# A change to a kernel

A Trainium2 kernel in raw Bass. Each change is traced through the code before it is run; then its result is given, and at the end why.

## The inputs

From the reference program:

~~~python
kernel_name = 'mk_seq_postln_d1_jaxref_r8_c759ae'
_drawn_inputs = setup_inputs
def setup_inputs(seed: int=0):
    np.random.seed(seed)
    _w = jnp.asarray
    def _L0_attn_setup():
        import jax, jax.numpy as jnp
        import numpy as np
        D_MODEL = 128
        N_HEADS = 16
        WINDOW = 32
        SEQ = 512
        BATCH = 1
        NEG_INF = -1e+30
        key = jax.random.key(seed)
        ks = jax.random.split(key, 5)
        scale = 0.02
        inp = {'x': jax.random.normal(ks[0], (BATCH, SEQ, D_MODEL), jnp.float32)}
        for i, name in enumerate(['Wq', 'Wk', 'Wv', 'Wo']):
            inp[name] = jax.random.normal(ks[1 + i], (D_MODEL, D_MODEL), jnp.float32) * scale
        for name in ['bq', 'bk', 'bv', 'bo']:
            inp[name] = jnp.zeros((D_MODEL,), jnp.float32)
        return inp
    _L0_attn_in = _L0_attn_setup()
    def _L0_ffn_setup():
        import jax, jax.numpy as jnp
        import numpy as np
        B, S, D, E, F, TOP_K = (4, 256, 128, 8, 512, 2)
        key = jax.random.key(seed)
        k0, k1, k2, k3 = jax.random.split(key, 4)
        init = lambda k, shape, fan: (jax.random.normal(k, shape, jnp.float32) / np.sqrt(fan)).astype(jnp.float32)
        return {'x': jax.random.normal(k0, (B, S, D), jnp.float32), 'gate_w': init(k1, (D, E), D), 'w1': init(k2, (E, D, F), D), 'b1': jnp.zeros((E, F), jnp.float32), 'w2': init(k3, (E, F, D), F), 'b2': jnp.zeros((E, D), jnp.float32)}
    _L0_ffn_in = _L0_ffn_setup()
    _d = {'L0_attn_x': _L0_attn_in['x'], 'L0_attn_Wq': _L0_attn_in['Wq'], 'L0_attn_bq': _L0_attn_in['bq'], 'L0_attn_Wk': _L0_attn_in['Wk'], 'L0_attn_bk': _L0_attn_in['bk'], 'L0_attn_Wv': _L0_attn_in['Wv'], 'L0_attn_bv': _L0_attn_in['bv'], 'L0_attn_Wo': _L0_attn_in['Wo'], 'L0_attn_bo': _L0_attn_in['bo'], 'L0_ffn_gate_w': _L0_ffn_in['gate_w'], 'L0_ffn_w1': _L0_ffn_in['w1'], 'L0_ffn_b1': _L0_ffn_in['b1'], 'L0_ffn_w2': _L0_ffn_in['w2'], 'L0_ffn_b2': _L0_ffn_in['b2']}
    _x0 = _d['L0_attn_x']
    _d['L0_attn_x'] = jax.random.normal(jax.random.fold_in(jax.random.key(seed), 1), (32, 256, 128), dtype=_x0.dtype)
    del _x0
    return _d
def setup_inputs(seed=0):
    import zlib
    import numpy as np
    out = dict(_drawn_inputs(seed))
    spreads = {'L0_attn_bq': (0.0, 0.8),
     'L0_attn_bk': (0.0, 0.8),
     'L0_attn_bv': (0.0, 0.1),
     'L0_attn_bo': (0.0, 0.1),
     'L0_ffn_b1': (0.0, 0.1),
     'L0_ffn_b2': (0.0, 0.1)}
    factors = {'L0_attn_Wq': 7.801, 'L0_attn_Wk': 7.443}
    for name, (base, spread) in spreads.items():
        noise = np.random.default_rng([zlib.crc32(name.encode()), seed]).standard_normal(out[name].shape)
        drawn = base * np.exp(spread * noise) if base else spread * noise
        out[name] = jnp.asarray(drawn.astype(out[name].dtype))
    for name, factor in factors.items():
        out[name] = (out[name] * factor).astype(out[name].dtype)
    return out
~~~

## The kernel

This version passes the check below. Parts that the changes do not touch are left out, as marked.

~~~python
import numpy as np
import concourse.bass as bass
from concourse import mybir
from contextlib import ExitStack
U32, I32 = mybir.dt.uint32, mybir.dt.int32
FP32, FP16, BF16 = mybir.dt.float32, mybir.dt.float16, mybir.dt.bfloat16
ALU = mybir.AluOpType
ACT = mybir.ActivationFunctionType
AX = mybir.AxisListType
P = 128
B, S, D = 32, 256, 128
H, HD, WINDOW = 16, 8, 32
TILES = B * S // P
TPB = S // P
NJ = P // WINDOW
KEYS = 2 * WINDOW
HALF = H // 2
UP = 64.0
SCORE_SCALE = float(HD) ** -0.5 / (UP * UP)
NEG = -1e30
EPS = 1e-5
QT = 4
QUADS = TILES // QT
QS = QT * P
GH, GL = 4, 4
KC = 3 * GL * HD
VW = HD + 1
VC = 2 * 4 * VW
OC = 2 * VW
BODY, FILL = 4, 3
FIRST, LAST = -QT, TILES + 7
BATCH_SIZES = [8] * 5 + [4] * 4 + [2] * 2 + [1] * 4
BATCH_START = [sum(BATCH_SIZES[:k]) for k in range(len(BATCH_SIZES))]
BATCHES = list(zip(BATCH_START, BATCH_SIZES))
BIG = 1e30
ZEROED = 5
NE, F, TOPK = 8, 512, 2
TOKENS = B * S
NT = 256
NH = NT // P
FC = F // P
REGION = TOKENS + NT
SLOTS = TOKENS * TOPK // NT + NE - 1
ROW = 132
YW = D + NE
C_ID, C_E1 = 128, 129
NOWHERE = float((1 << 20) // TOKENS)
WUP = 256.0
BUP = 128.0
CH = 4
W_B1, W_B2, W_ALL = 4 * F, 4 * F + 2 * FC, 4 * F + 2 * FC + D
WBUFS, XBUFS, DBUFS, ZROWS = 4, 3, 4, 3
CHUNKS = TILES // CH
ZBUFS, YBUFS, MBUFS, ZA = 4, 3, 3, 2
T_TOK, T_BASE, T_REV, T_SLOT = 0, TILES, TILES + NE, TILES + 2 * NE
TAB_W = T_SLOT + 2 * SLOTS
def view(ap, dims, offset=0):
    return bass.AP(tensor=ap.tensor, offset=ap.offset + offset, ap=[ap.ap[0]] + dims)
def reach(eng, sem, n):
    if not isinstance(n, int) or n > 0:
        eng.wait_ge(sem, n)
def fixed(eng, v):
    return v if isinstance(v, int) else eng.snap(v)
def live(t):
    return 0 <= t < TILES
def ready(k):
    t0, size = BATCHES[k]
    return t0 + size + 2
def ranked(k):
    return ready(k) + (2 if BATCHES[k][1] > 4 else 1)
def build(nc, x, xT_in_dram, wq, wk, wv, wo, bq, bk, bv, bo, gate_w, w1, b1, w2, b2, c_ident, c_seen, c_mask, c_tri, c_tab, out):
    xt_dram = x.rearrange("b (t p) d -> p (b t) d", p=P)
    out_t = out.rearrange("b (t p) d -> p (b t) d", p=P)
    ctx = ExitStack()
    with ctx:
        def sb(name, shape, dt=FP32):
            return ctx.enter_context(nc.sbuf_tensor(name, shape, dt))
        def sem(name):
            return ctx.enter_context(nc.semaphore(name))
        stage = sb("stage", [P, 448])
        tab = sb("tab", [P, TAB_W])
        tri = sb("tri", [P, P], BF16)
        ones16 = sb("ones16", [P, P], BF16)
        ident = sb("ident", [P, P])
        ident16 = sb("ident16", [P, P], BF16)
        seen = sb("seen", [P, 2, P], BF16)
        mask = sb("mask", [P, HALF, KEYS], BF16)
        Wq, Wk, Wv = (sb(n, [P, D]) for n in ("Wq", "Wk", "Wv"))
        Wox = sb("Wox", [P, YW])
        Wg = sb("Wg", [P, NE])
        Wgc = sb("Wgc", [P, NE])
        mean_w = sb("mean_w", [P, P])
        qb = sb("qb", [P, 1])
# ... lines 94 to 99 left out
        Y = sb("Y", [P, TILES, YW])
        xT = sb("xT", [P, 3, QS])
        q_nat = sb("q_nat", [P, 2, 2, QS], FP16)
        k_nat = sb("k_nat", [P, 2, 2, QS], FP16)
        Q4 = sb("Q4", [P, 2, GH, QS], FP16)
        VB = sb("VB", [P, 2, 2, QT * NJ, VC])
        KM_WORDS = 2 * H * (WINDOW + QS) // 2
        area = sb("area", [P, KM_WORDS])
        KM = area[:, :].bitcast(FP16).rearrange("p (b g l c) -> p b l g c", b=2, g=GH, l=GL)
        taken = [0]
        def late(words, pattern, dt=FP32, **sizes):
            a = area[:, taken[0]:taken[0] + words]
            taken[0] += words
            return (a if dt == FP32 else a.bitcast(dt)).rearrange(pattern, **sizes)
        E = sb("E", [P, 2, H * KEYS])
        PT = sb("PT", [P, 2, 2, NJ, P])
# ... lines 116 to 127 left out
        same = sb("same", [P, 8, NE])
# ... lines 129 to 134 left out
        where = sb("where", [P, 8, NE])
# ... lines 136 to 166 left out
        G = late(2 * FC * NT, "p (b c t) -> p b c t", b=2, c=FC)
# ... lines 168 to 184 left out
        pS = ctx.enter_context(nc.psum_tensor("pS", [P, 2, 512], FP32))
        pT = ctx.enter_context(nc.psum_tensor("pT", [P, 2, 512], FP32))
        pO = ctx.enter_context(nc.psum_tensor("pO", [P, 2, 512], FP32))
        pC = ctx.enter_context(nc.psum_tensor("pC", [P, 512], FP32))
        pM = ctx.enter_context(nc.psum_tensor("pM", [P, 512], FP32))
        m_out = pM[:, 0:YW]
        m_rank = pM[:, 256:256 + 8 * NE]
        xs = nc.dram_tensor("xs", (NE * REGION + NT, ROW), FP32, kind="Internal").ap()
        zs = nc.dram_tensor("zs", (TOPK * TOKENS, D), FP32, kind="Internal").ap()
        proj_in = sem("proj_in")
        consts_in = sem("consts_in")
        xT_in = [sem(f"xT_in_{n}") for n in range(3)]
        y_in = [sem(f"y_in_{n}") for n in range(3)]
        km_zero = sem("km_zero")
        zeroed = sem("zeroed")
        pad_zero = sem("pad_zero")
        vb_zero = sem("vb_zero")
        b2_zero = sem("b2_zero")
        proj_scaled = sem("proj_scaled")
        tables_cast = sem("tables_cast")
# ... lines 205 to 216 left out
        km_in = [sem("km_in_even"), sem("km_in_odd")]
        q4_in = [sem("q4_in_even"), sem("q4_in_odd")]
        vb_ones = sem("vb_ones")
# ... lines 220 to 286 left out
        def in_steps(s):
            return not isinstance(s, int) or 0 <= s < SLOTS
        def in_chunks(c):
            return not isinstance(c, int) or 0 <= c < CHUNKS
        def by_twos(eng, step, total):
            for i in range(FILL):
                for u in range(2):
                    step(i, u)
            with eng.Fori(FILL, total // 2) as i:
                for u in range(2):
                    step(i, u)
            for u in range(2):
                step(total // 2, u)
            step(total // 2 + 1, 0)
        def expert_steps(step):
            for s in range(SLOTS + 3):
                step(s)
        def total(c):
            return (pS, pT)[c % 4 // 2][:, c % 2, :]
        @block.sync
        def _(sp):
            def load_x(g):
                if 0 <= g < QUADS:
                    reach(sp, proj_full, QT * (g - 2))
                    sp.dma_start(xT[:, g % 3, :], xT_in_dram[:, g * QS:(g + 1) * QS]).then_inc(xT_in[g % 3], 16)
                    sp.dma_start(Y[:, g * QT:(g + 1) * QT, 0:D], xt_dram[:, g * QT:(g + 1) * QT, :]).then_inc(y_in[g % 3], 16)
            for w, d in ((Wk, wk), (Wq, wq)):
                sp.dma_start(w[:, :], d).then_inc(proj_in, 16)
            for w, d in ((kb, bk), (qb, bq)):
                sp.dma_start(w[:, :], d.rearrange("(a b) -> a b", b=1)).then_inc(proj_in, 16)
            load_x(0)
            sp.dma_start(ident[:, :], c_ident).then_inc(consts_in, 16)
            sp.dma_start(stage[:, 0:256], c_seen).then_inc(consts_in, 16)
            sp.dma_start(stage[:, 256:320], c_mask).then_inc(consts_in, 16)
            sp.dma_start(stage[:, 320:448], c_tri).then_inc(consts_in, 16)
            sp.dma_start(Wv[:, :], wv).then_inc(consts_in, 16)
            sp.dma_start(Wox[:, 0:D], wo).then_inc(consts_in, 16)
            sp.dma_start(Wg[:, :], gate_w).then_inc(consts_in, 16)
            sp.dma_start(tab[:, :], c_tab).then_inc(consts_in, 16)
            for w, d in ((vb_col, bv), (bo_col, bo)):
                sp.dma_start(w[:, :], d.rearrange("(a b) -> a b", b=1)).then_inc(consts_in, 16)
            sp.dma_start(bo_row[:, :], bo.rearrange("(a b) -> a b", a=1)).then_inc(consts_in, 16)
            def spread_k(g):
                if 0 <= g < QUADS:
                    reach(sp, k_split, g + 1)
                    reach(sp, scores_full, 2 * QT * (g - 1))
                    for part, have in enumerate((0, 0, 1)):
                        for l in range(GL):
                            r = part * GL * HD + l * HD
                            sp.dma_start(KM[r:r + HD, g % 2, l, :, WINDOW:],
                                         k_nat[l * GL * HD:(l + 1) * GL * HD, g % 2, have, :]).then_inc(km_in[g % 2], 16)
            def spread_q(g):
                if 0 <= g < QUADS:
                    reach(sp, q_split, g + 1)
                    reach(sp, scores_full, 2 * QT * (g - 1))
                    for part, have in enumerate((0, 1, 0)):
                        r = part * GL * HD
                        sp.dma_start(Q4[r:r + GL * HD, g % 2, :, :], q_nat[:, g % 2, have, :]).then_inc(q4_in[g % 2], 16)
            sp.wait_ge(zeroed, ZEROED)
            sp.wait_ge(km_zero, 2)
            spread_k(0)
            spread_q(0)
            load_x(1)
            sp.dma_start(b1_all, b1).then_inc(w_in, 16)
            sp.wait_ge(b2_zero, 2)
            for row in (0, 32):
                sp.dma_start(b2raw[row:row + 1, :, :], b2.rearrange("(a e) d -> a e d", a=1)).then_inc(b2_in, 16)
            sp.dma_start(xs[NE * REGION:NE * REGION + NT, :].rearrange("(n p) c -> p n c", p=P), padrow[:, :, :]).then_inc(tail_out, 16)
            for g in range(QUADS):
# ... lines 356 to 373 left out
            def load_rows(s):
                if in_steps(s):
                    row = sp.value_load(start_i[0:1, s:s + 1], min_val=0, max_val=NE * REGION)
                    reach(sp, dstf_done, s - XBUFS + 1)
                    sp.dma_start(xg[:, s % XBUFS, :, :], xs[bass.ds(row, NT), :].rearrange("(n p) c -> p n c", p=P)).then_inc(xg_in[s % XBUFS], 16)
            def load_weights(s):
                if in_steps(s):
                    e = sp.value_load(expert_i[0:1, s:s + 1], min_val=0, max_val=NE - 1)
                    reach(sp, z_full, s - WBUFS + 1)
                    sp.dma_start(wbuf32[:, s % WBUFS, :], wall_words[:, bass.ds(e, 1), :].rearrange("p a c -> p (a c)")).then_inc(wb_in[s % WBUFS], 16)
# ... lines 384 to 392 left out
            def load_chunk(c):
                if in_chunks(c):
                    reach(sp, sum_full, c - ZBUFS + 1)
                    sp.dma_start(zin[:, c % ZBUFS, :, :, :], zs_t[:, :, c * CH:(c + 1) * CH, :]).then_inc(z_in[c % ZBUFS], 16)
            def store_chunk(c):
                if in_chunks(c):
                    reach(sp, yout_done, c + 1)
                    sp.dma_start(out_t[:, c * CH:(c + 1) * CH, :], yout[:, c % YBUFS, :, :]).then_inc(yout_out[c % YBUFS], 16)
# ... lines 401 to 408 left out
        def _(pool):
            pool.memset(wup[:, :], WUP).then_inc(zeroed, 1)
            pool.memset(ones_row[:, :], 1.0).then_inc(zeroed, 1)
            pool.memset(neg_half[:, :], -0.5).then_inc(zeroed, 1)
            pool.memset(eps[:, :], EPS).then_inc(zeroed, 1)
            pool.memset(padrow[:, :, :], 0.0).then_inc(pad_zero, 1)
            pool.wait_ge(pad_zero, 1)
            pool.memset(padrow[:, :, C_ID:C_ID + 1], NOWHERE).then_inc(zeroed, 1)
            pool.memset(VB[:, :, :, :, :], 0.0).then_inc(vb_zero, 1)
            pool.wait_ge(vb_zero, 1)
            for b in range(2):
                pool.memset(view(VB[64 * b:64 * b + 64, 0, b, 0, :], [[2 * QT * NJ * VC, 2], [VW, QT * NJ * 8]], HD), 1.0).then_inc(vb_ones, 1)
                pool.wait_ge(vb_ones, b + 1)
            pool.memset(area[:, KM_WORDS // 2:], 0.0).then_inc(km_zero, 1)
            pool.memset(b2h, 0.0).then_inc(b2_zero, 1)
            pool.memset(b2raw[:, :, :], 0.0).then_inc(b2_zero, 1)
            pool.wait_ge(bias_done, 1)
            def split_weights(e, n):
                k = 2 * e + n
                raw = wall_words[:, e, n * F:(n + 1) * F]
                up = w_up32[:, k % 2, :]
                hi, lo = (wall[:, e, (2 * n + m) * F:(2 * n + m + 1) * F] for m in range(2))
                nc.gpsimd.tensor_tensor(up, raw, view(wup[:, :], [[0, F]]), ALU.mult).then_inc(w_up, 1)
                reach(pool, w_up, k + 1)
                nc.gpsimd.tensor_copy(hi, up).then_inc(w_hi, 1)
                reach(pool, w_hi, k + 1)
                nc.gpsimd.tensor_tensor(lo, up, hi, ALU.subtract).then_inc(w_lo, 1)
            def add_bias(g):
                reach(pool, y_in[g % 3], 16 * (g // 3 + 1))
                nc.gpsimd.tensor_tensor(Y[:, g * QT:(g + 1) * QT, 0:D], Y[:, g * QT:(g + 1) * QT, 0:D], view(bias[:, 0:D], [[0, QT], [1, D]]),
                                        ALU.add).then_inc(y_bias, 1)
            def root_of(k):
                t0, size = BATCHES[k]
                reach(pool, mv_done, t0 + size)
                nc.gpsimd.tensor_tensor(var_eps[:, k % 2, 0:size], mv[:, t0:t0 + size, 1], view(eps[:, :], [[0, size]]), ALU.add).then_inc(var_done, 1)
                reach(pool, var_done, k + 1)
                nc.gpsimd.tensor_tensor(rstd[:, t0:t0 + size], var_eps[:, k % 2, 0:size], view(neg_half[:, :], [[0, size]]), ALU.pow).then_inc(rstd_done, 1)
            def dispatch(t, k, s):
                reach(pool, pos_done, k + 1)
                reach(pool, y_done, t + 1)
                for c in range(TOPK):
                    if live(s):
                        reach(pool, scores_full, 2 * s + c + 1)
                    nc.gpsimd.indirect_dma_start(xs, bass.IndirectOffsetOnAxis(ap=pos[:, c, t:t + 1], axis=0),
                                                 Y[:, t, 0:ROW], None).then_inc(rows_out[t % BODY], 16)
# ... lines 454 to 467 left out
            def scatter(j):
                if in_steps(j):
                    u, v = j % DBUFS, j % ZROWS
                    reach(pool, dst_done, j + 1)
                    reach(pool, z_done, j + 1)
                    for n in range(NH):
                        nc.gpsimd.indirect_dma_start(zs, bass.IndirectOffsetOnAxis(ap=dst[:, u, n:n + 1], axis=0), zrow[:, v, n, :], None,
                                                     bounds_check=TOPK * TOKENS - 1, oob_is_err=False).then_inc(zs_out[v], 16)
            expert_steps(scatter)
            for c in range(CHUNKS + 1):
# ... lines 478 to 483 left out
                if in_chunks(g):
                    reach(pool, var2_done, g + 1)
                    reach(pool, yout_done, g - MBUFS + 1)
                    nc.gpsimd.tensor_tensor(rstd2[:, g % MBUFS, :], var2[:, g % MBUFS, :], view(neg_half[:, :], [[0, CH]]), ALU.pow).then_inc(rstd2_done, 1)
        @block.scalar
        def _(act):
            act.wait_ge(proj_in, 16 * 4)
            for w in (Wk[:, :], kb[:, :], Wq[:, :], qb[:, :]):
                nc.scalar.mul(w, w, UP).then_inc(proj_scaled, 1)
            def split_of(s):
                g, part = s // QT + 1, s % QT
                if not 0 <= g < QUADS:
                    return
                p = g % 2
                if part == 0:
                    reach(act, k_full, g + 1)
                    reach(act, km_in[p], 16 * 3 * GL * (g // 2))
                    nc.scalar.activation(k_nat[:, p, 0, :], pC[:, :], ACT.Identity, bias=kb[:, :]).then_inc(k_hi, 1)
                elif part == 1:
                    reach(act, q_full, g + 1)
                    reach(act, q4_in[p], 16 * 3 * (g // 2))
                    nc.scalar.activation(q_nat[:, p, 0, :], pC[:, :], ACT.Identity, bias=qb[:, :]).then_inc(q_hi, 1)
                else:
                    n = 2 * (part - 2)
                    reach(act, v_full, 2 * g + part - 1)
                    act.wait_ge(vb_ones, 2)
                    reach(act, pv_full, 2 * QT * (g - 1))
                    for b in range(2):
# ... lines 512 to 514 left out
            def setup():
                act.wait_ge(setup_mm, 2)
                nc.scalar.copy(E[:, 0, 0:P], pO[:, 0, 0:P]).then_inc(setup_rd, 1)
                act.wait_ge(setup_mm, 3)
                nc.scalar.copy(Wox[:, D:YW], pO[:, 1, 0:NE]).then_inc(setup_rd, 1)
                act.wait_ge(setup_mm, 4)
                nc.scalar.copy(bias[:, :], pT[:, 0, 0:YW]).then_inc(bias_done, 1)
            def probs(t):
                if live(t):
                    for a in range(2):
                        reach(act, probsT_full, 2 * t + a + 1)
                        reach(act, pv_full, 2 * (t - 1))
                        nc.scalar.copy(PT[:, t % 2, a, :, :].rearrange("p j q -> p (j q)"), pT[:, a, :]).then_inc(probsT_done, 1)
            def exps(t, a):
                if live(t):
                    reach(act, shifted, 2 * t + a + 1)
                    reach(act, probsT_full, 2 * (t - 1))
                    nc.scalar.activation(E[:, t % 2, a * 512:(a + 1) * 512], pS[:, a, :], ACT.Exp, scale=SCORE_SCALE).then_inc(exp_done, 1)
# ... lines 533 to 542 left out
            def expert(s):
# ... lines 544 to 553 left out
                if in_steps(g):
# ... lines 555 to 557 left out
                    for half in range(2):
                        reach(act, h_full, 2 * g + half + 1)
                        for k in range(2):
                            c = 2 * half + k
                            last = nc.scalar.activation(G[:, w, c, :], bank[:, half, k * NT:(k + 1) * NT], ACT.Gelu, scale=1 / (UP * WUP),
                                                        bias=b1_now[:, g % WBUFS, c:c + 1])
                    last.then_inc(gelu_done, 1)
            expert_steps(expert)
            for c in range(CHUNKS + 2):
                if in_chunks(c):
                    u = c % ZBUFS
                    reach(act, z_in[u], 16 * (c // ZBUFS + 1))
                    for n in range(ZA):
                        last = nc.scalar.activation(zin[:, u, 0, n, :], zin[:, u, 0, n, :], ACT.Identity, scale=wts[:, c * CH + n, 0:1])
                    last.then_inc(z0a_done, 1)
                g = c - 2
                if in_chunks(g):
# ... lines 575 to 577 left out
                    for n in range(CH):
                        last = nc.scalar.activation(yout[:, w, n, :], total(g)[:, n * D:(n + 1) * D], ACT.Identity,
                                                    scale=rstd2[:, v, n:n + 1], bias=nmr2[:, v, n:n + 1])
                    last.then_inc(yout_done, 1)
        @block.vector
        def _(dve):
            nc.vector.memset(area[:, 0:KM_WORDS // 2], 0.0).then_inc(km_zero, 1)
            nc.vector.memset(mean_w[:, :], 1.0 / D).then_inc(tables_cast, 1)
            nc.vector.memset(ones_f[:, :], 1.0)
            nc.vector.memset(ones16[:, :], 1.0).then_inc(tables_cast, 1)
            nc.vector.memset(carry[:, :, :], 0.0).then_inc(tables_cast, 1)
            dve.wait_ge(consts_in, 16 * 11)
            nc.vector.tensor_copy(ident16[:, :], ident[:, :]).then_inc(tables_cast, 1)
            nc.vector.tensor_copy(seen[:, :, :], stage[:, 0:256]).then_inc(tables_cast, 1)
            nc.vector.tensor_copy(mask[:, :, :], view(stage[:, 256:320], [[0, HALF], [1, KEYS]])).then_inc(tables_cast, 1)
            nc.vector.tensor_copy(tri[:, :], stage[:, 320:448]).then_inc(tables_cast, 1)
            def centre():
                dve.wait_ge(setup_mm, 1)
                nc.vector.tensor_tensor(Wgc[:, :], Wg[:, :], pM[:, 0:NE], ALU.subtract).then_inc(setup_rd, 1)
                dve.wait_ge(bias_done, 1)
                nc.vector.tensor_copy(Y[:, :, D:YW], view(bias[:, D:YW], [[0, TILES], [1, NE]])).then_inc(y_bias, 1)
            def biases():
                dve.wait_ge(b2_zero, 2)
                dve.wait_ge(b2_in, 32)
                nc.vector.memset(ones2[:, :], UP * WUP / BUP)
                nc.vector.tensor_scalar(b2h[0:64, :, :], b2raw[:, :, :], BUP, None, ALU.mult).then_inc(b2_done, 1)
                dve.wait_ge(b2_done, 1)
                nc.vector.scalar_tensor_tensor(out=b2h[32:64, :, :], in0=b2raw[32:64, :, :], scalar=BUP, in1=b2h[32:64, :, :],
                                               op0=ALU.mult, op1=ALU.subtract).then_inc(b2_done, 1)
            routes = [0]
            def chained(ins):
                routes[0] += 1
                ins.then_inc(route, 1)
                dve.wait_ge(route, routes[0])
            def residual(t):
                if live(t):
                    reach(dve, y_bias, t // QT + 2)
                    reach(dve, proj_full, t + 1)
                    nc.vector.tensor_tensor(Y[:, t, :], m_out, Y[:, t, :], ALU.add).then_inc(r1_done, 1)
            def row_max(t, a):
                if live(t):
                    reach(dve, scores_full, 2 * t + a + 1)
                    with nc.allow_low_precision(reason="a shift that numerator and denominator share"):
                        nc.vector.tensor_reduce(out=nmax[:, t % 2, a * HALF:(a + 1) * HALF], in_=pS[:, a, :].rearrange("p (h k) -> p h k", k=KEYS),
                                                axis=AX.X, op=ALU.max, negate=True).then_inc(nmax_done, 1)
            def inverse(t):
                if live(t):
                    reach(dve, pv_full, 2 * (t + 1))
                    nc.vector.reciprocal(rec[:, t % 2, :], view(pO[:, t % 2, :], [[VW, 4 * NJ]], HD)).then_inc(rec_done, 1)
            def normalise(t):
                if live(t):
                    reach(dve, rec_done, t + 1)
                    nc.vector.tensor_tensor(O2[:, t % 2, :, :, :].rearrange("p a j (b d) -> p (a j b) d", d=HD),
                                            view(pO[:, t % 2, :], [[VW, 4 * NJ], [1, HD]]),
                                            view(rec[:, t % 2, :], [[1, 4 * NJ], [0, HD]]), ALU.mult).then_inc(norm_done, 1)
            def turn(t):
                if live(t):
                    reach(dve, norm_done, t + 1)
                    reach(dve, proj_full, t - 1)
                    nc.vector.transpose(attnT[:, t % 2, :], O2[:, t % 2, :, :, :].rearrange("p a j c -> p j a c")).then_inc(attnT_done, 1)
# ... lines 638 to 650 left out
            def spread(t):
                if live(t):
                    reach(dve, r1_done, t + 1)
                    nc.vector.bn_stats(stats[:, t % 2, :], Y[:, t, 0:D]).then_inc(stats_done, 1)
            def moments(t):
                if live(t):
                    reach(dve, stats_done, t + 1)
                    nc.vector.bn_aggr(mv[:, t, :], stats[:, t % 2, :]).then_inc(mv_done, 1)
            def layer_norm(t, k):
                reach(dve, rstd_done, k + 1)
                nc.vector.tensor_scalar(Y[:, t, 0:D], Y[:, t, 0:D], mv[:, t, 0:1], rstd[:, t:t + 1], ALU.subtract, ALU.mult).then_inc(y_done, 1)
            def first_choice(k):
                t0, size = BATCHES[k]
                logit = Y[:, t0:t0 + size, D:YW]
                rev = view(tab[:, T_REV:T_REV + NE], [[0, size], [1, NE]])
                over = lambda column: view(column, [[1, size], [0, NE]])
                chained(nc.vector.tensor_reduce(out=vals[:, 0, t0:t0 + size], in_=logit, axis=AX.X, op=ALU.max))
                chained(nc.vector.tensor_tensor(same[:, 0:size, :], logit, over(vals[:, 0, t0:t0 + size]), ALU.is_equal))
                chained(nc.vector.tensor_tensor(mark[:, 0:size, :], same[:, 0:size, :], rev, ALU.mult))
                chained(nc.vector.tensor_reduce(out=idx[:, 0, 0:size], in_=mark[:, 0:size, :], axis=AX.X, op=ALU.max))
                chained(nc.vector.tensor_tensor(hot[:, 0, 0:size, :], rev, over(idx[:, 0, 0:size]), ALU.is_equal))
                chained(nc.vector.scalar_tensor_tensor(out=rest[:, 0:size, :], in0=hot[:, 0, 0:size, :], scalar=-BIG, in1=logit,
                                                       op0=ALU.mult, op1=ALU.add))
# ... lines 674 to 691 left out
            def positions(k):
                t0, size = BATCHES[k]
                reach(dve, rank_full, k + 1)
                nc.vector.tensor_tensor(where[:, 0:size, :], m_rank[:, 0:size * NE].rearrange("p (t e) -> p t e", e=NE),
                                        view(tab[:, T_BASE:T_BASE + NE], [[0, size], [1, NE]]), ALU.add).then_inc(rank_read, 1)
                dve.wait_ge(rank_read, k + 1)
                chained(nc.vector.tensor_tensor(picked[:, :, 0:size, :], hot[:, :, 0:size, :], view(where[:, 0, :], [[0, TOPK], [NE, size], [1, NE]]), ALU.mult))
                with nc.allow_low_precision(reason="whole numbers below 2 ** 24"):
                    nc.vector.tensor_reduce(out=pos[:, :, t0:t0 + size], in_=picked[:, :, 0:size, :], axis=AX.X, op=ALU.add).then_inc(pos_done, 1)
# ... lines 701 to 733 left out
            def then(ins):
                made[0] += 1
                ins.then_inc(table, 1)
                dve.wait_ge(table, made[0])
# ... lines 738 to 814 left out
        def _(pe):
            def projections(s):
# ... lines 817 to 820 left out
                if part == 0:
                    reach(pe, xT_in[g % 3], 16 * (g // 3 + 1))
                    reach(pe, proj_scaled, 4)
                    reach(pe, v_done, 2 * g)
                    nc.tensor.matmul(pC[:, :], Wk[:, :], x_at, start=True, stop=True).then_inc(k_full, 1)
                elif part == 1:
                    reach(pe, k_split, g + 1)
                    nc.tensor.matmul(pC[:, :], Wq[:, :], x_at, start=True, stop=True).then_inc(q_full, 1)
                else:
                    n = 2 * (part - 2)
                    reach(pe, consts_in, 16 * 11)
                    reach(pe, q_split, g + 1)
                    reach(pe, v_done, 2 * g + part - 2)
                    for m in range(2 * NJ):
                        c = n * P + m * WINDOW
                        for b in range(2):
                            for half in range(1 if c else 2):
                                rows = slice(64 * b, 64 * b + 64) if c else slice(64 * b + 32 * half, 64 * b + 32 * half + 32)
                                keys = x_at[:, c - WINDOW:c + WINDOW] if c else x_at[:, 0:WINDOW]
                                last = nc.tensor.matmul(pC[rows, m * 64:(m + 1) * 64], keys, Wv[:, b * 64:(b + 1) * 64],
                                                        start=True, stop=True, skip_group_check=True)
                    last.then_inc(v_full, 1)
            def setup():
                pe.wait_ge(tables_cast, 7)
                pe.wait_ge(zeroed, ZEROED)
                nc.tensor.matmul(pM[:, 0:NE], mean_w[:, :], Wg[:, :], start=True, stop=True).then_inc(setup_mm, 1)
                nc.tensor.transpose(pO[:, 0, 0:P], Wox[:, 0:D], ident[:, :]).then_inc(setup_mm, 1)
                pe.wait_ge(setup_rd, 2)
                nc.tensor.matmul(pO[:, 1, 0:NE], E[:, 0, 0:P], Wgc[:, :], start=True, stop=True).then_inc(setup_mm, 1)
                pe.wait_ge(setup_rd, 3)
                nc.tensor.matmul(pT[:, 0, 0:YW], view(vb_col[:, :], [[0, P]]), Wox[:, :], start=True, stop=False, skip_group_check=True)
                nc.tensor.matmul(pT[:, 0, 0:D], ones_row[:, :], bo_row[:, :], start=False, stop=True, skip_group_check=True)
                nc.tensor.matmul(pT[:, 0, D:YW], view(bo_col[:, :], [[0, P]]), Wgc[:, :], start=False, stop=True, skip_group_check=True).then_inc(setup_mm, 1)
                pe.wait_ge(bias_done, 1)
            def scores(t, a):
                if live(t):
                    g, first = t // QT, t % 2
                    reach(pe, km_in[g % 2], 16 * 3 * GL * (g // 2 + 1))
                    reach(pe, q4_in[g % 2], 16 * 3 * (g // 2 + 1))
                    reach(pe, exp_done, 2 * (t - 1) + a + 1)
                    nc.tensor.matmul(pS[:, a, :], seen[:, first, :], mask[:, :, :], start=True, stop=False, skip_group_check=True)
                    for half in range(2):
                        gh = 2 * a + half
                        for j in range(NJ):
                            c = (t % QT) * P + j * WINDOW
                            last = nc.tensor.matmul(pS[32 * j:32 * j + 32, a, half * GL * KEYS:(half + 1) * GL * KEYS], Q4[0:KC, g % 2, gh, c:c + WINDOW],
                                                    KM[0:KC, g % 2, :, gh, c:c + KEYS], start=False, stop=True, skip_group_check=True)
                    last.then_inc(scores_full, 1)
            def turn_probs(t, a):
                if live(t):
                    reach(pe, exp_done, 2 * t + a + 1)
                    reach(pe, probsT_done, 2 * (t - 1) + a + 1)
                    for hp in range(4):
                        k = 4 * a + hp
                        last = nc.tensor.transpose(view(pT[:, a, :], [[P, NJ], [1, WINDOW]], hp * WINDOW), E[:, t % 2, k * P:(k + 1) * P], ident[:, :])
                    last.then_inc(probsT_full, 1)
            def shift(t, a):
                if live(t):
                    reach(pe, nmax_done, 2 * t + a + 1)
                    nc.tensor.matmul(pS[:, a, :], ident16[:, :], view(nmax[:, t % 2, a * HALF:(a + 1) * HALF], [[1, HALF], [0, KEYS]]),
                                     start=False, stop=True, skip_group_check=True).then_inc(shifted, 1)
            def weigh(t, a):
                if live(t):
                    g = t // QT
                    reach(pe, probsT_done, 2 * t + a + 1)
                    reach(pe, norm_done, t - 1)
                    reach(pe, v_done, 2 * (g + 1))
                    for j in range(NJ):
                        for hp in range(4):
                            values = view(VB[:, g % 2, 0, (t % QT) * NJ + j, :], [[NJ * QT * VC, 2], [1, VW]], (4 * a + hp) * VW)
                            last = nc.tensor.matmul(pO[32 * hp:32 * hp + 32, t % 2, (a * NJ + j) * OC:(a * NJ + j + 1) * OC],
                                                    PT[:, t % 2, a, j, hp * WINDOW:(hp + 1) * WINDOW], values, start=True, stop=True, skip_group_check=True)
                    last.then_inc(pv_full, 1)
            def project(t):
                if live(t):
                    g, c = t // QT, (t % QT) * P
                    reach(pe, attnT_done, t + 1)
                    reach(pe, r1_done, t)
                    nc.tensor.matmul(m_out, attnT[:, t % 2, :], Wox[:, :], start=True, stop=False, skip_group_check=True)
                    nc.tensor.matmul(pM[:, D:YW], xT[:, g % 3, c:c + P], Wgc[:, :], start=False, stop=True, skip_group_check=True).then_inc(proj_full, 1)
            def rank(k):
                t0, size = BATCHES[k]
                h16 = hot16[:, k % 2, 0:size * NE]
                reach(pe, hot16_done, k + 1)
                reach(pe, carry_done, k)
                reach(pe, rank_read, k)
                nc.tensor.matmul(m_rank[:, 0:size * NE], tri[:, :], h16, start=True, stop=False, skip_group_check=True)
                for n in range(1, size):
                    nc.tensor.matmul(m_rank[:, n * NE:size * NE], ones16[:, :], h16[:, 0:(size - n) * NE], start=False, stop=False, skip_group_check=True)
                nc.tensor.matmul(m_rank[:, 0:size * NE], ones16[:, :], view(carry[:, k % 2, :], [[0, size], [1, NE]]),
                                 start=False, stop=True, skip_group_check=True).then_inc(rank_full, 1)
# ... lines 912 to 937 left out
            def expert(s):
# ... lines 939 to 959 left out
                if in_steps(z):
# ... lines 961 to 964 left out
                    for n in range(NH):
                        o = pO[:, u, n * D:(n + 1) * D]
                        nc.tensor.matmul(o, ones2[:, :], wbuf[:, z % WBUFS, W_B2:W_ALL], start=True, stop=False)
                        for c in range(FC):
                            for hp, part in ((Hh, 0), (Hh, 1), (Hl, 0)):
                                last = nc.tensor.matmul(o, hp[:, u, c, n * P:(n + 1) * P], wts2[:, part, c, :],
                                                        start=False, stop=(c == FC - 1 and part == 0 and hp is Hl))
                    last.then_inc(z_full, 1)
            expert_steps(expert)
            for c in range(CHUNKS):
# ... lines 975 to 977 left out
                reach(pe, z1_done, c + 1)
                nc.tensor.matmul(total(c), ident[:, :], zin[:, u, 1, :, :], start=False, stop=False)
                reach(pe, z0a_done, c + 1)
                reach(pe, z0b_done, c + 1)
                nc.tensor.matmul(total(c), ident[:, :], zin[:, u, 0, :, :], start=False, stop=True).then_inc(sum_full, 1)
def constants():
    seen = np.zeros((P, 2, P), np.float32)
    for c in range(P):
        seen[c % WINDOW, :, c] = 1
    seen[WINDOW, 0, 0:WINDOW] = 1
    mask = np.zeros((P, KEYS), np.float32)
    q, k = np.arange(WINDOW)[:, None], np.arange(KEYS)[None, :]
    ago = q + WINDOW - k
    mask[:WINDOW] = np.where((ago >= 0) & (ago < WINDOW), 0, NEG)
    mask[WINDOW, :WINDOW] = NEG
    t, e, r = np.arange(TILES), np.arange(NE), np.arange(P)[:, None]
    wide = lambda v: np.broadcast_to(np.asarray(v, np.float32), (P, len(v)))
    steps = np.arange(SLOTS)
    tab = np.concatenate([(r * TILES + t[None]) / TOKENS, wide(e * REGION), wide(NE - e),
                          wide(steps), wide(steps * NT)], 1).astype(np.float32)
    return {"tri": np.triu(np.ones((P, P), np.float32), 1), "tab": tab, "ident": np.eye(P, dtype=np.float32), "seen": seen.reshape(P, -1), "mask": mask}
def kernel(**inputs):
    import concourse.bacc as bacc
    from concourse.bass_utils import run_bass_kernel_spmd
    nc = bacc.Bacc("TRN2", target_bir_lowering=False, num_devices=1)
    a = {k: np.ascontiguousarray(v) for k, v in inputs.items()}
    by_low = lambda w: np.ascontiguousarray(w.reshape(-1, GH, GL, HD).transpose(0, 2, 3, 1).reshape(w.shape))
    arrays = {"x": a["L0_attn_x"], "xT_in_dram": np.ascontiguousarray(a["L0_attn_x"].reshape(TOKENS, D).T),
              "wq": by_low(a["L0_attn_Wq"]), "wk": by_low(a["L0_attn_Wk"]),
              "wv": np.ascontiguousarray(a["L0_attn_Wv"].reshape(D, 2, 4, 2, HD).transpose(0, 3, 1, 2, 4).reshape(D, D)),
              "wo": np.ascontiguousarray(a["L0_attn_Wo"].reshape(2, 4, 2, HD, D).transpose(1, 0, 2, 3, 4).reshape(D, D)),
              "bq": by_low(a["L0_attn_bq"]), "bk": by_low(a["L0_attn_bk"]),
              "bv": np.ascontiguousarray(a["L0_attn_bv"].reshape(2, 4, 2, HD).transpose(1, 0, 2, 3).reshape(D)), "bo": a["L0_attn_bo"],
              "gate_w": a["L0_ffn_gate_w"],
              "w1": np.ascontiguousarray(a["L0_ffn_w1"].transpose(1, 0, 2)),
              "b1": np.ascontiguousarray(a["L0_ffn_b1"].reshape(NE, FC, P).transpose(2, 0, 1)),
              "w2": np.ascontiguousarray(a["L0_ffn_w2"].reshape(NE, FC, P, D).transpose(2, 0, 1, 3).reshape(P, NE, FC * D)),
              "b2": a["L0_ffn_b2"]}
    tables = constants()
    arrays.update({"c_" + k: tables[k] for k in ("ident", "seen", "mask", "tri", "tab")})
    args = [nc.dram_tensor(k, v.shape, mybir.dt.from_np(v.dtype), kind="ExternalInput").ap() for k, v in arrays.items()]
    args.append(nc.dram_tensor("out", (B, S, D), FP32, kind="ExternalOutput").ap())
    build(nc, *args)
    r = run_bass_kernel_spmd(nc, [arrays], core_ids=[0])
    return r.results[0]["out"]
~~~

## The check

Each version is built for the chip and then run in the instruction-level simulator with its race detector on. The run must end, and the outputs must be finite and agree with the reference within bounds. A version can fail by a data race, a semaphore race, a deadlock, NaN or inf, wrong values, a read of memory that it has not written, or a refusal by the build. The simulator fills memory that was never written with NaN and refuses most reads of bytes that still belong to an earlier tile.

## Change 1, to the kernel above

~~~diff
--- before.py
+++ after.py
@@ -17,13 +17,14 @@
 HALF = H // 2
 UP = 64.0
 SCORE_SCALE = float(HD) ** -0.5 / (UP * UP)
-NEG = -1e30
+FAR = 65504.0
 EPS = 1e-5
 QT = 4
 QUADS = TILES // QT
 QS = QT * P
-GH, GL = 4, 4
-KC = 3 * GL * HD
+GH, GL = 8, 2
+MR = 2 * WINDOW
+KC = MR + 3 * GL * HD
 VW = HD + 1
 VC = 2 * 4 * VW
 OC = 2 * VW
@@ -68,7 +69,7 @@
     return t0 + size + 2
 def ranked(k):
     return ready(k) + (2 if BATCHES[k][1] > 4 else 1)
-def build(nc, x, xT_in_dram, wq, wk, wv, wo, bq, bk, bv, bo, gate_w, w1, b1, w2, b2, c_ident, c_seen, c_mask, c_tri, c_tab, out):
+def build(nc, x, xT_in_dram, wq, wk, wv, wo, bq, bk, bv, bo, gate_w, w1, b1, w2, b2, c_ident, c_kmask, c_qhot, c_tri, c_tab, out):
     xt_dram = x.rearrange("b (t p) d -> p (b t) d", p=P)
     out_t = out.rearrange("b (t p) d -> p (b t) d", p=P)
     ctx = ExitStack()
@@ -77,14 +78,12 @@
             return ctx.enter_context(nc.sbuf_tensor(name, shape, dt))
         def sem(name):
             return ctx.enter_context(nc.semaphore(name))
-        stage = sb("stage", [P, 448])
+        stage = sb("stage", [P, P])
         tab = sb("tab", [P, TAB_W])
         tri = sb("tri", [P, P], BF16)
         ones16 = sb("ones16", [P, P], BF16)
         ident = sb("ident", [P, P])
         ident16 = sb("ident16", [P, P], BF16)
-        seen = sb("seen", [P, 2, P], BF16)
-        mask = sb("mask", [P, HALF, KEYS], BF16)
         Wq, Wk, Wv = (sb(n, [P, D]) for n in ("Wq", "Wk", "Wv"))
         Wox = sb("Wox", [P, YW])
         Wg = sb("Wg", [P, NE])
@@ -105,6 +104,7 @@
         VB = sb("VB", [P, 2, 2, QT * NJ, VC])
         KM_WORDS = 2 * H * (WINDOW + QS) // 2
         area = sb("area", [P, KM_WORDS])
+        KM_flat = area[:, :].bitcast(FP16).rearrange("p (b h c) -> p b h c", b=2, h=H)
         KM = area[:, :].bitcast(FP16).rearrange("p (b g l c) -> p b l g c", b=2, g=GH, l=GL)
         taken = [0]
         def late(words, pattern, dt=FP32, **sizes):
@@ -193,6 +193,7 @@
         zs = nc.dram_tensor("zs", (TOPK * TOKENS, D), FP32, kind="Internal").ap()
         proj_in = sem("proj_in")
         consts_in = sem("consts_in")
+        masks_in = [sem("masks_in_even"), sem("masks_in_odd")]
         xT_in = [sem(f"xT_in_{n}") for n in range(3)]
         y_in = [sem(f"y_in_{n}") for n in range(3)]
         km_zero = sem("km_zero")
@@ -316,9 +317,7 @@
                 sp.dma_start(w[:, :], d.rearrange("(a b) -> a b", b=1)).then_inc(proj_in, 16)
             load_x(0)
             sp.dma_start(ident[:, :], c_ident).then_inc(consts_in, 16)
-            sp.dma_start(stage[:, 0:256], c_seen).then_inc(consts_in, 16)
-            sp.dma_start(stage[:, 256:320], c_mask).then_inc(consts_in, 16)
-            sp.dma_start(stage[:, 320:448], c_tri).then_inc(consts_in, 16)
+            sp.dma_start(stage[:, :], c_tri).then_inc(consts_in, 16)
             sp.dma_start(Wv[:, :], wv).then_inc(consts_in, 16)
             sp.dma_start(Wox[:, 0:D], wo).then_inc(consts_in, 16)
             sp.dma_start(Wg[:, :], gate_w).then_inc(consts_in, 16)
@@ -332,18 +331,18 @@
                     reach(sp, scores_full, 2 * QT * (g - 1))
                     for part, have in enumerate((0, 0, 1)):
                         for l in range(GL):
-                            r = part * GL * HD + l * HD
+                            r = MR + part * GL * HD + l * HD
                             sp.dma_start(KM[r:r + HD, g % 2, l, :, WINDOW:],
-                                         k_nat[l * GL * HD:(l + 1) * GL * HD, g % 2, have, :]).then_inc(km_in[g % 2], 16)
+                                         k_nat[l * GH * HD:(l + 1) * GH * HD, g % 2, have, :]).then_inc(km_in[g % 2], 16)
             def spread_q(g):
                 if 0 <= g < QUADS:
                     reach(sp, q_split, g + 1)
                     reach(sp, scores_full, 2 * QT * (g - 1))
                     for part, have in enumerate((0, 1, 0)):
-                        r = part * GL * HD
+                        r = MR + part * GL * HD
                         sp.dma_start(Q4[r:r + GL * HD, g % 2, :, :], q_nat[:, g % 2, have, :]).then_inc(q4_in[g % 2], 16)
             sp.wait_ge(zeroed, ZEROED)
-            sp.wait_ge(km_zero, 2)
+            sp.wait_ge(km_zero, 1)
             spread_k(0)
             spread_q(0)
             load_x(1)
@@ -419,7 +418,6 @@
             for b in range(2):
                 pool.memset(view(VB[64 * b:64 * b + 64, 0, b, 0, :], [[2 * QT * NJ * VC, 2], [VW, QT * NJ * 8]], HD), 1.0).then_inc(vb_ones, 1)
                 pool.wait_ge(vb_ones, b + 1)
-            pool.memset(area[:, KM_WORDS // 2:], 0.0).then_inc(km_zero, 1)
             pool.memset(b2h, 0.0).then_inc(b2_zero, 1)
             pool.memset(b2raw[:, :, :], 0.0).then_inc(b2_zero, 1)
             pool.wait_ge(bias_done, 1)
@@ -487,6 +485,9 @@
                     nc.gpsimd.tensor_tensor(rstd2[:, g % MBUFS, :], var2[:, g % MBUFS, :], view(neg_half[:, :], [[0, CH]]), ALU.pow).then_inc(rstd2_done, 1)
         @block.scalar
         def _(act):
+            for p in range(2):
+                act.dma_start(KM_flat[0:MR, p, :, :], view(c_kmask, [[0, H], [1, WINDOW + QS]])).then_inc(masks_in[p], 16)
+                act.dma_start(Q4[0:MR, p, :, :], view(c_qhot, [[0, GH], [1, QS]])).then_inc(masks_in[p], 16)
             act.wait_ge(proj_in, 16 * 4)
             for w in (Wk[:, :], kb[:, :], Wq[:, :], qb[:, :]):
                 nc.scalar.mul(w, w, UP).then_inc(proj_scaled, 1)
@@ -581,16 +582,14 @@
                     last.then_inc(yout_done, 1)
         @block.vector
         def _(dve):
-            nc.vector.memset(area[:, 0:KM_WORDS // 2], 0.0).then_inc(km_zero, 1)
+            nc.vector.memset(area[MR:P, :], 0.0).then_inc(km_zero, 1)
             nc.vector.memset(mean_w[:, :], 1.0 / D).then_inc(tables_cast, 1)
             nc.vector.memset(ones_f[:, :], 1.0)
             nc.vector.memset(ones16[:, :], 1.0).then_inc(tables_cast, 1)
             nc.vector.memset(carry[:, :, :], 0.0).then_inc(tables_cast, 1)
-            dve.wait_ge(consts_in, 16 * 11)
+            dve.wait_ge(consts_in, 16 * 9)
             nc.vector.tensor_copy(ident16[:, :], ident[:, :]).then_inc(tables_cast, 1)
-            nc.vector.tensor_copy(seen[:, :, :], stage[:, 0:256]).then_inc(tables_cast, 1)
-            nc.vector.tensor_copy(mask[:, :, :], view(stage[:, 256:320], [[0, HALF], [1, KEYS]])).then_inc(tables_cast, 1)
-            nc.vector.tensor_copy(tri[:, :], stage[:, 320:448]).then_inc(tables_cast, 1)
+            nc.vector.tensor_copy(tri[:, :], stage[:, :]).then_inc(tables_cast, 1)
             def centre():
                 dve.wait_ge(setup_mm, 1)
                 nc.vector.tensor_tensor(Wgc[:, :], Wg[:, :], pM[:, 0:NE], ALU.subtract).then_inc(setup_rd, 1)
@@ -828,7 +827,7 @@
                     nc.tensor.matmul(pC[:, :], Wq[:, :], x_at, start=True, stop=True).then_inc(q_full, 1)
                 else:
                     n = 2 * (part - 2)
-                    reach(pe, consts_in, 16 * 11)
+                    reach(pe, consts_in, 16 * 9)
                     reach(pe, q_split, g + 1)
                     reach(pe, v_done, 2 * g + part - 2)
                     for m in range(2 * NJ):
@@ -841,7 +840,7 @@
                                                         start=True, stop=True, skip_group_check=True)
                     last.then_inc(v_full, 1)
             def setup():
-                pe.wait_ge(tables_cast, 7)
+                pe.wait_ge(tables_cast, 5)
                 pe.wait_ge(zeroed, ZEROED)
                 nc.tensor.matmul(pM[:, 0:NE], mean_w[:, :], Wg[:, :], start=True, stop=True).then_inc(setup_mm, 1)
                 nc.tensor.transpose(pO[:, 0, 0:P], Wox[:, 0:D], ident[:, :]).then_inc(setup_mm, 1)
@@ -854,17 +853,18 @@
                 pe.wait_ge(bias_done, 1)
             def scores(t, a):
                 if live(t):
-                    g, first = t // QT, t % 2
+                    g = t // QT
+                    if t % QT == 0 and g < 2:
+                        pe.wait_ge(masks_in[g], 32)
                     reach(pe, km_in[g % 2], 16 * 3 * GL * (g // 2 + 1))
                     reach(pe, q4_in[g % 2], 16 * 3 * (g // 2 + 1))
                     reach(pe, exp_done, 2 * (t - 1) + a + 1)
-                    nc.tensor.matmul(pS[:, a, :], seen[:, first, :], mask[:, :, :], start=True, stop=False, skip_group_check=True)
-                    for half in range(2):
-                        gh = 2 * a + half
+                    for n in range(GH // 2):
+                        gh = GH // 2 * a + n
                         for j in range(NJ):
                             c = (t % QT) * P + j * WINDOW
-                            last = nc.tensor.matmul(pS[32 * j:32 * j + 32, a, half * GL * KEYS:(half + 1) * GL * KEYS], Q4[0:KC, g % 2, gh, c:c + WINDOW],
-                                                    KM[0:KC, g % 2, :, gh, c:c + KEYS], start=False, stop=True, skip_group_check=True)
+                            last = nc.tensor.matmul(pS[32 * j:32 * j + 32, a, n * GL * KEYS:(n + 1) * GL * KEYS], Q4[0:KC, g % 2, gh, c:c + WINDOW],
+                                                    KM[0:KC, g % 2, :, gh, c:c + KEYS], start=n == 0, stop=True, skip_group_check=True)
                     last.then_inc(scores_full, 1)
             def turn_probs(t, a):
                 if live(t):
@@ -981,21 +981,22 @@
                 reach(pe, z0b_done, c + 1)
                 nc.tensor.matmul(total(c), ident[:, :], zin[:, u, 0, :, :], start=False, stop=True).then_inc(sum_full, 1)
 def constants():
-    seen = np.zeros((P, 2, P), np.float32)
-    for c in range(P):
-        seen[c % WINDOW, :, c] = 1
-    seen[WINDOW, 0, 0:WINDOW] = 1
-    mask = np.zeros((P, KEYS), np.float32)
-    q, k = np.arange(WINDOW)[:, None], np.arange(KEYS)[None, :]
-    ago = q + WINDOW - k
-    mask[:WINDOW] = np.where((ago >= 0) & (ago < WINDOW), 0, NEG)
-    mask[WINDOW, :WINDOW] = NEG
+    r, k = np.arange(WINDOW)[:, None], np.arange(WINDOW)[None, :]
+    later = np.where(k > r, -FAR, 0)
+    kmask = np.zeros((2, WINDOW, 1 + QT * NJ, WINDOW))
+    qhot = np.zeros((2, WINDOW, QT * NJ, WINDOW))
+    for m in range(-1, QT * NJ):
+        kmask[m % 2, :, 1 + m] = later
+        kmask[(m + 1) % 2, :, 1 + m] = -FAR if (m + 1) % (S // WINDOW) == 0 else -FAR - later
+        if m >= 0:
+            qhot[m % 2, :, m] = FAR * np.eye(WINDOW)
     t, e, r = np.arange(TILES), np.arange(NE), np.arange(P)[:, None]
     wide = lambda v: np.broadcast_to(np.asarray(v, np.float32), (P, len(v)))
     steps = np.arange(SLOTS)
     tab = np.concatenate([(r * TILES + t[None]) / TOKENS, wide(e * REGION), wide(NE - e),
                           wide(steps), wide(steps * NT)], 1).astype(np.float32)
-    return {"tri": np.triu(np.ones((P, P), np.float32), 1), "tab": tab, "ident": np.eye(P, dtype=np.float32), "seen": seen.reshape(P, -1), "mask": mask}
+    return {"tri": np.triu(np.ones((P, P), np.float32), 1), "tab": tab, "ident": np.eye(P, dtype=np.float32),
+            "kmask": kmask.reshape(MR, -1).astype(np.float16), "qhot": qhot.reshape(MR, -1).astype(np.float16)}
 def kernel(**inputs):
     import concourse.bacc as bacc
     from concourse.bass_utils import run_bass_kernel_spmd
@@ -1014,7 +1015,7 @@
               "w2": np.ascontiguousarray(a["L0_ffn_w2"].reshape(NE, FC, P, D).transpose(2, 0, 1, 3).reshape(P, NE, FC * D)),
               "b2": a["L0_ffn_b2"]}
     tables = constants()
-    arrays.update({"c_" + k: tables[k] for k in ("ident", "seen", "mask", "tri", "tab")})
+    arrays.update({"c_" + k: tables[k] for k in ("ident", "kmask", "qhot", "tri", "tab")})
     args = [nc.dram_tensor(k, v.shape, mybir.dt.from_np(v.dtype), kind="ExternalInput").ap() for k, v in arrays.items()]
     args.append(nc.dram_tensor("out", (B, S, D), FP32, kind="ExternalOutput").ap())
     build(nc, *args)
~~~

### Trace

1. The hunks, in order.
 - Constants: `NEG` goes and `FAR = 65504.0` arrives. `GH, GL` changes from 4, 4 to 8, 2. `MR = 64`, and `KC` changes from 96 to 64 + 3·2·8 = 112.
 - `build` signature: `c_seen, c_mask` become `c_kmask, c_qhot`.
 - SBUF: `stage` shrinks to [128,128]; `seen` and `mask` go. `Q4` grows through `GH`. `KM_flat` is a new view of `area`.
 - Semaphores: `masks_in`, two of them.
 - SP: two constant loads are dropped; spread rows start at `MR`; `km_zero` is awaited at 1.
 - Pool: the memset of half of `area` goes.
 - ACT: four mask DMAs come first.
 - DVE: memset of `area[MR:P, :]`; two casts are dropped; `consts_in` is awaited at 9·16.
 - PE: `consts_in` at 9·16, `tables_cast` at 5; `scores` loses the mask matmul and sets `start=n == 0`.
 - Host: new tables and array names.

2. Counts of the altered waits. `consts_in` is raised by ident, tri, Wv, Wox, Wg, tab, vb_col, bo_col and bo_row, nine DMAs, so 144 = `16 * 9` on both DVE and PE. `tables_cast` is raised by mean_w, ones16, carry, ident16 and tri: 5, which matches `pe.wait_ge(tables_cast, 5)`. `km_zero` is raised once, by `nc.vector.memset(area[MR:P, :], 0.0)`, and SP waits for 1. `km_in` takes 3·GL = 6 DMAs per quad, 96; PE waits for `16 * 3 * GL * (g // 2 + 1)` and ACT for `16 * 3 * GL * (g // 2)`, both through `GL`. `q4_in` still takes 3 DMAs. Whether an omitted line waits on one of the old totals cannot be read from the page. All printed totals are reachable.

3. Mask DMAs. `KM_flat[0:MR, p, :, :]` is [64, 16, 544] FP16. `kmask` has shape (2, 32, 17, 32), reshaped to (64, 544), and `view(c_kmask, [[0, H], [1, WINDOW + QS]])` keeps the row dimension [544, 64], so the source is also [64, 16, 544]. `qhot` is (64, 512), and the view gives [64, 8, 512], equal to `Q4[0:MR, p, :, :]`. Both dtypes are float16, so no cast is asked of this queue; the Trainium skill's DMA page ties casts to GPSIMD, and permits plain copies from ACT and a repeated source. Each DMA has 64·16 = 1024 or 64·8 = 512 short runs, far below the per-engine limit of 65,535. The largest value, 65504, is finite in float16.

4. Are mask rows written before PE reads them, and does anyone else write them? `masks_in[p]` gets 16 from each of two DMAs, and `pe.wait_ge(masks_in[g], 32)` stands at t = 0 for g = 0 and at t = 4 for g = 1. Parity 0 at g = 2 reuses the same bytes. Other writers: the DVE memset covers partitions 64 to 127; spread_k starts at r = 64, its last block being r = 64 + 2·16 + 8 = 104, ending at 112; spread_q writes 64:80, 80:96 and 96:112. No overlap with 0:64. The full total of 32 means both DMAs landed, so sharing the semaphore is harmless. The four DMAs wait for nothing, which leaves no path to a cycle.

5. Are all the bytes of rows 64 to 111 defined? For a given l-block of rows, spread_k writes only `KM[r:r + HD, g % 2, l, :, WINDOW:]`. The other l, and columns 0:32, must be zero. `area[MR:P, :]` zeroes all 8704 words of those partitions, so Pool's removed half is included. SP's `sp.wait_ge(km_zero, 1)` precedes the first spread. Q4 rows 64:112 are completely written by three DMAs of 16 partitions × 8 × 512, and rows 112 up are outside `0:KC`. Closed.

6. Head order. `by_low` lays columns out as (l, hd, g). k_nat row = l·64 + hd·8 + g. The source `k_nat[l * GH * HD:(l + 1) * GH * HD, ...]` is 64 rows, read as (hd, g); the destination is 8 partitions × 8 groups × 512. Row l·64 + 3·8 + 5 thus goes to partition r + 3, group 5. Q4: 128 rows read as (l·8 + hd, g) into 16 partitions × 8. The two agree. Output: bank a, n, l has head 2·(4a + n) + l = 8a + 2n + l. The former order was 4·(2a + half) + l, also 8a + 0..7 in ascending order. So `E`, the transposes and `VB` see unchanged head columns.

7. Mask values. Query block m selects row (m%2, q) with weight FAR. For the same key block, `kmask[m % 2, :, 1 + m] = later` gives −FAR when k > q. For block m−1, the second assignment writes parity m%2: −FAR when m is a multiple of 8, else −FAR − later, which is 0 for k > q and −FAR for k ≤ q. That is the rule `0 <= ago < 32` with ago = q + 32 − k.
 - m = 0: columns 0:32, parity 0, are all −FAR. The keys there are zero.
 - m = 8: the previous block is 7, written with (7+1)%8 = 0, all masked; this is the batch edge since S/WINDOW = 8.
 - m = 15: block 14 gets −FAR − later in row parity 1, its own block gets `later` in parity 1.
 The two parities never collide, since one key block serves its own queries and the next block's on opposite rows. A quad is 512 tokens, exactly two batches, so column block 0 never needs real keys.

8. Is −FAR² strong enough? 65504² ≈ 4.29e9; times SCORE_SCALE 8.63e-5 gives about −3.7e5, so exp is zero. Visible keys receive exactly 0 from all 64 mask rows: their selected kmask entry is 0 and every other qhot entry is 0. Accuracy of visible scores is unaffected, and each query has at least its own key visible.

9. PSUM bits. For bank a, n = 0 runs j = 0..3 with start on partitions 32j, columns 0:128. The Trainium skill's PSUM page says such a start clears the bits of the whole 2 KiB bank on the written quadrant. For n = 1, 2, 3, start is false at columns 128n, whose bits are clear, so they overwrite. The outer loop over n means no later start hits a quadrant again. Columns reach 4·128 = 512, so the whole bank is fresh. `shift` then adds onto set bits. Question: could a start erase scores still being read? `reach(pe, exp_done, 2 * (t - 1) + a + 1)` remains ahead of it, and ACT's exp follows shift, which followed DVE's row maximum. No reader is left.

10. Legality of the matmul. Stationary is [112, 32], moving [112, 2, 64] FP16, both from partition 0; output starts at 32j. Rows 96:112 take the fourth row group, and the column tile still matches the output quadrant. One bank, 128 columns. DVE's memset starts at partition 64, a quadrant boundary.

11. Leftover names and space. `seen`, `mask`, `NEG` and `first` have no printed user. Host array order ident, kmask, qhot, tri, tab matches the signature. SBUF per partition: Q4 +8192, stage −1280, seen −512, mask −1024, a net +5376 bytes. The total cannot be formed because many allocations are left out, so this stays a risk.

12. Reuse of `area` later. `G` and the other late views overlay rows 0:64. The mask DMAs are complete before PE's first `scores` of each parity, and `h_full`, which gates ACT's write of `G`, comes from PE after those waits. The mask rows are thus ordered ahead of `G`.

13. Weighing. No printed line yields a fault. The riskiest new access is PE reading KM and Q4 rows 0:64, closed by `pe.wait_ge(masks_in[g], 32)`. What remains is the unformed SBUF sum and unseen lines. The forecast is a pass, with a refusal for space as the next likeliest ending.

Verdict before the run: it passes the check (chance of passing: 85 in 100).

### Result

The version passed the check. It also gave the right result on a Trainium2 chip.

## Why change 1 passed

A near version failed with a data race:

~~~text
RaceCondition: Serialization hazard (Pool instruction with Q7 core 0 writing SBUF partitions 64-79 then Pool instruction with Q7 core 4 writing SBUF partitions 64-79): the earlier instruction is Pool instruction #14 and engine Pool is only synchronized with Pool instructions through #13 when the current instruction issues; two Q7 cores both reading, or both writing, the same 16 SBUF partitions at the same time can corrupt data and hang the Pool engine (seen on trn2 hardware). Make the Pool engine wait for the earlier instruction's completion before it issues the current one.
Earlier instruction:
[cut]
~~~

From that version to this one:

~~~diff
--- before.py
+++ after.py
@@ -343,5 +343,5 @@
                         sp.dma_start(Q4[r:r + GL * HD, g % 2, :, :], q_nat[:, g % 2, have, :]).then_inc(q4_in[g % 2], 16)
             sp.wait_ge(zeroed, ZEROED)
-            sp.wait_ge(km_zero, 2)
+            sp.wait_ge(km_zero, 1)
             spread_k(0)
             spread_q(0)
@@ -419,5 +419,4 @@
                 pool.memset(view(VB[64 * b:64 * b + 64, 0, b, 0, :], [[2 * QT * NJ * VC, 2], [VW, QT * NJ * 8]], HD), 1.0).then_inc(vb_ones, 1)
                 pool.wait_ge(vb_ones, b + 1)
-            pool.memset(area[MR:P, KM_WORDS // 2:], 0.0).then_inc(km_zero, 1)
             pool.memset(b2h, 0.0).then_inc(b2_zero, 1)
             pool.memset(b2raw[:, :, :], 0.0).then_inc(b2_zero, 1)
@@ -584,5 +583,5 @@
         @block.vector
         def _(dve):
-            nc.vector.memset(area[MR:P, 0:KM_WORDS // 2], 0.0).then_inc(km_zero, 1)
+            nc.vector.memset(area[MR:P, :], 0.0).then_inc(km_zero, 1)
             nc.vector.memset(mean_w[:, :], 1.0 / D).then_inc(tables_cast, 1)
             nc.vector.memset(ones_f[:, :], 1.0)
~~~

The place where it could most easily have broken is zeroing the K rows `MR:P`. Here one DVE instruction, `nc.vector.memset(area[MR:P, :], 0.0)`, zeroes all 8704 words of partitions 64 to 127, and `sp.wait_ge(km_zero, 1)` holds the first spread behind it.

The near version split this work and left half to Pool: `pool.memset(area[MR:P, KM_WORDS // 2:], 0.0)`. Started at partition 64, its core 0 writes 64-79, which is the earlier access in the message. In program order it comes right after the VB memset that `pool.wait_ge(vb_ones, b + 1)` covers, which fits "#14" with Pool synchronized through #13. The later instruction's text is cut; it is likely `pool.memset(b2h, 0.0)`, whose core 4 would reach 64-79 from start 0. No wait stands between them.

The deciding rule comes from the message: two Q7 cores may not write the same 16 partitions unless Pool waits for the first.

In the kernel before the change, Pool's `area[:, KM_WORDS // 2:]` started at 0, so that memset kept the core map of a full-height neighbour. The VB memset at start 64 stays in both kernels and is protected by `pool.wait_ge(vb_ones, b + 1)`. In the passing version it is Pool's last printed memset with a nonzero start, and that wait follows it.

The trace in hindsight. Step 5 decided it: it ties the single DVE memset to the count of 1 that SP awaits, and checks that all rows 64 to 111 are defined. 

What the trace missed is Pool's core map: step 5 noted that Pool's half was now included, yet no step asked what a Pool memset starting at partition 64 would do to its neighbours. Step 12 rested partly on left-out PE code in `expert` for the order of `h_full`, and step 11 left the space sum open at +5376 bytes. The pass settles that the build fits. It also settles step 2's doubt about an omitted wait on an old total, for the simulator; the chip result was right as well.

To carry over. When a change moves the start partition of a Pool memset, check the next Pool instructions with another start on the same partitions for a completion wait between them; a DVE memset of the whole region, with the semaphore count lowered to match, avoids that pair.
